# A change to a kernel

A Trainium2 kernel in Tile for eight cores. Each change is traced through the code before it is run; then its result is given, and at the end why.

## The inputs

From the reference program:

~~~python
kernel_name = 'mk_prb_d1_jaxref_r8_114a4e'
~~~

The reference program's inputs, by name, type and shape, before any split over the cores:

~~~text
L0_attn_x: bfloat16 [4, 512, 256]
L0_attn_wq: bfloat16 [256, 2048]
L0_attn_w_down: bfloat16 [256, 128]
L0_attn_w_up: bfloat16 [128, 4096]
L0_attn_wo: bfloat16 [2048, 256]
L0_ffn_gate_w: bfloat16 [8, 256]
L0_ffn_w1: bfloat16 [8, 256, 176]
L0_ffn_w2: bfloat16 [8, 176, 256]
L0_ffn_w3: bfloat16 [8, 256, 176]
L0_ffn_sw1: bfloat16 [256, 176]
L0_ffn_sw2: bfloat16 [176, 256]
L0_ffn_sw3: bfloat16 [256, 176]
~~~

## The kernel

This version passes the check below.

~~~python
import numpy as np
import ml_dtypes
import concourse.bass as bass
import concourse.tile as tile
from concourse import mybir
from concourse.masks import make_identity
from concourse.kernels.custom_comms.operand import get_peer_info
from concourse.libnrt import ArmIdentity
BF = mybir.dt.bfloat16
F32 = mybir.dt.float32
U32 = mybir.dt.uint32
ACTF = mybir.ActivationFunctionType
ALU = mybir.AluOpType
ET = mybir.EngineType
def input_shard_spec():
    return {
        "L0_attn_x": (("core_a", "core_b"), None, None),
        "L0_attn_wq": (None, "hbm"),
        "L0_attn_w_up": (None, "hbm"),
        "L0_attn_wo": ("hbm", None),
        "L0_ffn_w1": ("hbm", None, None),
        "L0_ffn_w3": ("hbm", None, None),
        "L0_ffn_w2": ("hbm", None, None),
        "L0_ffn_sw1": (None, "hbm"),
        "L0_ffn_sw3": (None, "hbm"),
        "L0_ffn_sw2": ("hbm", None),
    }
def rope_tables():
    inv = 1.0 / 10000.0 ** (np.arange(0, 128, 2, dtype=np.float32) / np.float32(128))
    ang = np.arange(512, dtype=np.float32)[:, None] * inv[None, :].astype(np.float32)
    cos = np.cos(ang).T
    sin = np.sin(ang).T
    cos = np.concatenate([cos, cos], 0).astype(ml_dtypes.bfloat16)
    sin = np.concatenate([sin, sin], 0).astype(ml_dtypes.bfloat16)
    return np.ascontiguousarray(np.stack([cos, sin, -sin], 1))
def kernel(tc, ins, outs):
    nc = tc.nc
    x = ins["L0_attn_x"]
    out = outs[0]
    pid = nc.vector.partition_id()
    cs_dram = nc.inline_tensor(rope_tables(), name="rope_cs")
    from contextlib import ExitStack
    with ExitStack() as st:
        cpool = st.enter_context(tc.sbuf_pool(name="const", bufs=1))
        wpool = st.enter_context(tc.sbuf_pool(name="weights", bufs=1))
        apool = st.enter_context(tc.sbuf_pool(name="acts", bufs=1))
        rpool = st.enter_context(tc.sbuf_pool(name="rope", bufs=2))
        ppool = st.enter_context(tc.sbuf_pool(name="probs", bufs=2))
        opool = st.enter_context(tc.sbuf_pool(name="onorm", bufs=3))
        psp = st.enter_context(tc.psum_pool(name="ps", bufs=8))
        def smt():
            return psp.tile([128, 512], F32, name="bank")
        x_sb = apool.tile([128, 4, 256], BF, name="x_sb")
        xv = x.rearrange("b (i p) d -> p (b i) d", p=128)
        nc.sync.dma_start(x_sb[:, 0:2, :], xv[:, 0:2, :])
        nc.scalar.dma_start(x_sb[:, 2:4, :], xv[:, 2:4, :])
        wd = wpool.tile([128, 2, 128], BF, name="wd")
        nc.sync.dma_start(wd[:], ins["L0_attn_w_down"].rearrange("(p k) c -> p k c", k=2))
        gw_sb = wpool.tile([8, 256], BF, name="gw_sb")
        nc.sync.dma_start(gw_sb[:], ins["L0_ffn_gate_w"][:, :])
        wup = wpool.tile([128, 8, 2, 128], BF, name="wup")
        nc.sync.dma_start(wup[:].rearrange("p h s c -> p (h s c)"), ins["L0_attn_w_up"][:, :])
        wq = wpool.tile([128, 2, 1024], BF, name="wq")
        nc.sync.dma_start(wq[:], ins["L0_attn_wq"].rearrange("(p k) c -> p k c", k=2))
        cs = wpool.tile([128, 3, 512], BF, name="cs")
        nc.sync.dma_start(cs[:], cs_dram[:, :, :])
        w1 = wpool.tile([128, 4, 2, 176], BF, name="w1")
        w3 = wpool.tile([128, 4, 2, 176], BF, name="w3")
        sw1 = wpool.tile([128, 2, 88], BF, name="sw1")
        sw3 = wpool.tile([128, 2, 88], BF, name="sw3")
        nc.sync.dma_start(w1[:], ins["L0_ffn_w1"].rearrange("e (p k) h -> p e k h", k=2))
        nc.sync.dma_start(w3[:], ins["L0_ffn_w3"].rearrange("e (p k) h -> p e k h", k=2))
        nc.sync.dma_start(sw1[:], ins["L0_ffn_sw1"].rearrange("(p k) h -> p k h", k=2))
        nc.sync.dma_start(sw3[:], ins["L0_ffn_sw3"].rearrange("(p k) h -> p k h", k=2))
        wo = wpool.tile([128, 8, 256], BF, name="wo")
        nc.sync.dma_start(wo[:], ins["L0_attn_wo"].rearrange("(h p) d -> p h d", p=128))
        w2 = wpool.tile([128, 7, 256], BF, name="w2")
        w2f = ins["L0_ffn_w2"].rearrange("e h d -> (e h) d")
        sw2 = ins["L0_ffn_sw2"]
        nc.gpsimd.memset(w2[:, 6, :], 0.0)
        nc.sync.dma_start(w2[:, 0:5, :], w2f[0:640, :].rearrange("(j p) d -> p j d", p=128))
        nc.sync.dma_start(w2[0:64, 5, :], w2f[640:704, :])
        nc.sync.dma_start(w2[64:128, 5, :], sw2[0:64, :])
        nc.sync.dma_start(w2[0:24, 6, :], sw2[64:88, :])
        scr = cpool.tile([128, 2], F32, name="scr")
        nc.vector.memset(scr[:], 1.0)
        nc.scalar.activation(scr[:, 0:1], scr[:, 1:2], ACTF.Sqrt)
        ident = cpool.tile([128, 128], BF, name="ident")
        make_identity(nc, ident[:])
        warm = cpool.tile([128, 512], BF, name="warm")
        nc.gpsimd.memset(warm[:], 0.0)
        wps = smt()
        def warmup(n):
            for _ in range(n):
                nc.tensor.matmul(wps[:], lhsT=warm[:, 0:128], rhs=warm[:], start=True, stop=True)
        warmup(3)
        ones = cpool.tile([128, 128], BF, name="ones")
        nc.vector.memset(ones[:], 1.0)
        iota8 = cpool.tile([128, 8], F32, name="iota8")
        nc.gpsimd.iota(iota8[:], pattern=[[1, 8]], base=0, channel_multiplier=0, allow_small_or_imprecise_dtypes=True)
        iown = cpool.tile([128, 4], F32, name="iown")
        nc.vector.tensor_copy(iown[:], iota8[:, bass.ds((pid % 2) * 4, 4)])
        ckv1 = apool.tile([128, 4, 129], BF, name="ckv1")
        nc.vector.memset(ckv1[:, :, 128:129], 1.0)
        def tr_x(src, dst, eng):
            v = src[:].rearrange("p i (d k) -> p i k d", k=2)
            for h in range(2):
                ps = smt()
                pb = ps[:].bitcast(BF)[:, 0:512].rearrange("p (k t) -> p k t", k=2)
                for i in range(2):
                    for k in range(2):
                        nc.tensor.transpose(pb[:, k, i * 128 : (i + 1) * 128], v[:, 2 * h + i, k, :], ident[:])
                eng[h](dst[:, :, h * 256 : h * 256 + 256], pb)
        xT = apool.tile([128, 2, 512], BF, name="xT")
        tr_x(x_sb, xT, [nc.scalar.copy, nc.scalar.copy])
        warmup(4)
        stats = apool.tile([128, 4, 6], F32, name="stats")
        mv = apool.tile([128, 4, 2], F32, name="mv")
        for i in range(4):
            nc.vector.bn_stats(stats[:, i, :], x_sb[:, i, :])
            nc.vector.bn_aggr(mv[:, i, :], stats[:, i, :])
        vare = apool.tile([128, 4], F32, name="vare")
        nc.vector.tensor_scalar(vare[:], mv[:, :, 1], 1e-5, None, ALU.add)
        sd = apool.tile([128, 4], F32, name="sd")
        nc.scalar.activation(sd[:], vare[:], ACTF.Sqrt)
        rstd = apool.tile([128, 4], F32, name="rstd")
        nc.vector.reciprocal(rstd[:], sd[:])
        xn = apool.tile([128, 4, 256], BF, name="xn")
        for i in range(4):
            nc.vector.tensor_scalar(xn[:, i, :], x_sb[:, i, :], mv[:, i, 0:1], rstd[:, i : i + 1], ALU.subtract, ALU.mult)
        scr2 = cpool.tile([128, 1], F32, name="scr2")
        nc.scalar.activation(scr2[:], sd[:, 0:1], ACTF.Exp, scale=-1.0)
        xnT = apool.tile([128, 2, 512], BF, name="xnT")
        tr_x(xn, xnT, [nc.vector.tensor_copy, nc.vector.tensor_copy])
        gwT = apool.tile([128, 2, 8], BF, name="gwT")
        gps = smt()
        gpb = gps[:].bitcast(BF)[:, 0:16].rearrange("p (k e) -> p k e", k=2)
        gv = gw_sb[:].rearrange("e (d k) -> e k d", k=2)
        for k in range(2):
            nc.tensor.transpose(gpb[:, k, :], gv[:, k, :], ident[0:8, 0:8])
        nc.vector.tensor_copy(gwT[:], gpb)
        lps = smt()
        for k in range(2):
            nc.tensor.matmul(lps[:, 32:40], lhsT=ones[:], rhs=gwT[:, k, :], start=(k == 0), stop=(k == 1))
        for i in range(4):
            for k in range(2):
                nc.tensor.matmul(
                    lps[:, i * 8 : i * 8 + 8], lhsT=xT[:, k, i * 128 : (i + 1) * 128], rhs=gwT[:, k, :], start=(k == 0), stop=(k == 1)
                )
        mG = apool.tile([128, 4, 8], F32, name="mG")
        nc.vector.tensor_tensor(
            mG[:], lps[:, 32:40].unsqueeze(1).to_broadcast([128, 4, 8]), mv[:, :, 0:1].to_broadcast([128, 4, 8]), ALU.mult
        )
        lg = apool.tile([128, 4, 8], F32, name="lg")
        nc.vector.tensor_tensor(lg[:], lps[:, 0:32].rearrange("p (i e) -> p i e", e=8), mG[:], ALU.subtract)
        lg2 = apool.tile([128, 4, 8], F32, name="lg2")
        nc.vector.tensor_tensor(lg2[:], lg[:], rstd[:].unsqueeze(2).to_broadcast([128, 4, 8]), ALU.mult)
        eg = apool.tile([128, 4, 8], F32, name="eg")
        nc.scalar.activation(eg[:], lg2[:], ACTF.Exp, scale=-1.0)
        nc.vector.tensor_scalar(eg[:], eg[:], 1.0, None, ALU.add)
        sg = apool.tile([128, 4, 8], F32, name="sg")
        nc.vector.reciprocal(sg[:], eg[:])
        mx = apool.tile([128, 4, 8], F32, name="mx")
        mi = apool.tile([128, 4, 8], U32, name="mi")
        for i in range(4):
            nc.vector.max(mx[:, i, :], sg[:, i, :])
            nc.vector.max_index(mi[:, i, :], mx[:, i, :], sg[:, i, :])
        mif = apool.tile([128, 4, 2], F32, name="mif")
        nc.vector.tensor_copy(mif[:], mi[:, :, 0:2])
        den = apool.tile([128, 4], F32, name="den")
        nc.vector.scalar_tensor_tensor(den[:], mx[:, :, 0], 1e-20, mx[:, :, 1], ALU.add, ALU.add)
        rden = apool.tile([128, 4], F32, name="rden")
        nc.vector.reciprocal(rden[:], den[:])
        wts = apool.tile([128, 4, 2], F32, name="wts")
        nc.vector.scalar_tensor_tensor(
            wts[:], mx[:, :, 0:2], 1.25, rden[:].unsqueeze(2).to_broadcast([128, 4, 2]), ALU.mult, ALU.mult
        )
        eq = apool.tile([128, 4, 2, 4], F32, name="eq")
        nc.vector.tensor_tensor(
            eq[:], iown[:].unsqueeze(1).unsqueeze(1).to_broadcast([128, 4, 2, 4]), mif[:].unsqueeze(3).to_broadcast([128, 4, 2, 4]), ALU.is_equal
        )
        nc.vector.tensor_tensor(eq[:], eq[:], wts[:].unsqueeze(3).to_broadcast([128, 4, 2, 4]), ALU.mult)
        cown = apool.tile([128, 4, 4], F32, name="cown")
        nc.vector.tensor_tensor(cown[:], eq[:, :, 0, :], eq[:, :, 1, :], ALU.add)
        ckvT = apool.tile([128, 512], BF, name="ckvT")
        ps = smt()
        for k in range(2):
            nc.tensor.matmul(ps[:], lhsT=wd[:, k, :], rhs=xnT[:, k, :], start=(k == 0), stop=(k == 1))
        nc.scalar.copy(ckvT[:], ps[:])
        wk = wpool.tile([128, 4, 2, 2, 64], BF, name="wk")
        for s in range(2):
            nc.gpsimd.tensor_copy(wk[:, :, s], wup[:, :, 0, :].rearrange("p (g a) (c s) -> p g s a c", g=4, s=2)[:, :, s])
        wqv = wq[:].rearrange("p k (g c s) -> p k g s c", g=4, s=2)
        cos_b = cs[:, 0:1, :].to_broadcast([128, 2, 512])
        sin_b = cs[:, 1:3, :]
        rot_all = apool.tile([128, 4, 2, 2, 512], BF, name="rot_all")
        kr_all = rot_all[:, :, 0]
        qr_all = rot_all[:, :, 1]
        def rope(g, w, mm):
            raw = rpool.tile([128, 2, 512], BF, name="raw", bufs=4)
            for h in range(2):
                ps = smt()
                mm(ps, h)
                nc.scalar.copy(raw[:, h, :], ps[:])
            A = rpool.tile([128, 2, 512], BF, name="A", bufs=3)
            B = rpool.tile([128, 2, 512], BF, name="B", bufs=3)
            nc.vector.tensor_tensor(A[:], raw[:], cos_b, ALU.mult)
            (nc.vector if g == 0 else nc.gpsimd).tensor_tensor(B[:], raw[:], sin_b, ALU.mult)
            nc.vector.tensor_tensor(rot_all[:, g, w], A[:], B[:, ::-1, :], ALU.add)
        def proj(g):
            def mmq(ps, h):
                for k in range(2):
                    nc.tensor.matmul(ps[:], lhsT=wqv[:, k, g, h, :], rhs=xnT[:, k, :], start=(k == 0), stop=(k == 1))
            def mmk(ps, h):
                nc.tensor.matmul(ps[:], lhsT=wk[:, g, h].rearrange("p a c -> p (a c)"), rhs=ckvT[:], start=True, stop=True)
            rope(g, 1, mmq)
            rope(g, 0, mmk)
        proj(0)
        ps = smt()
        cb = ps[:].bitcast(BF)[:, 0:512].rearrange("p (i c) -> p i c", c=128)
        for i in range(4):
            nc.tensor.transpose(cb[:, i, :], ckvT[:, i * 128 : (i + 1) * 128], ident[:])
        nc.scalar.copy(ckv1[:, :, 0:128], cb)
        gt = apool.tile([128, 4, 896], BF, name="gt")
        nc.gpsimd.memset(gt[:, :, 792:896], 0.0)
        def moe_up(i, c):
            segs = (0, 1) if c == 0 else (2, 3)
            ts = slice(i * 128, (i + 1) * 128)
            hu = []
            for wt, swt in ((w1, sw1), (w3, sw3)):
                ps = smt()
                hu.append(ps)
                for k in range(2):
                    nc.tensor.matmul(
                        ps[:, 0:352].rearrange("p (e h) -> p e h", e=2),
                        lhsT=xnT[:, k, ts],
                        rhs=wt[:, segs[0] : segs[0] + 2, k, :],
                        start=(k == 0),
                        stop=(k == 1),
                    )
                if c == 1:
                    for k in range(2):
                        nc.tensor.matmul(ps[:, 352:440], lhsT=xnT[:, k, ts], rhs=swt[:, k, :], start=(k == 0), stop=(k == 1))
            hps, ups = hu
            width = 352 if c == 0 else 440
            th = opool.tile([128, 440], F32, name="th", bufs=2)
            nc.scalar.activation(th[:, 0:width], hps[:, 0:width], ACTF.Tanh, scale=0.5)
            sl = opool.tile([128, 440], BF, name="sl")
            nc.vector.scalar_tensor_tensor(sl[:, 0:width], th[:, 0:width], 1.0, hps[:, 0:width], ALU.add, ALU.mult)
            for n, e in enumerate(segs):
                nc.vector.scalar_tensor_tensor(
                    gt[:, i, e * 176 : e * 176 + 176],
                    ups[:, n * 176 : n * 176 + 176],
                    cown[:, i, e : e + 1],
                    sl[:, n * 176 : n * 176 + 176],
                    ALU.mult,
                    ALU.mult,
                )
            if c == 1:
                nc.vector.scalar_tensor_tensor(gt[:, i, 704:792], ups[:, 352:440], 0.5, sl[:, 352:440], ALU.mult, ALU.mult)
        gT = apool.tile([128, 7, 512], BF, name="gT")
        def gtr(m):
            w = 128
            ps = smt()
            pb = ps[:].bitcast(BF)[:, 0:512]
            for i in range(4):
                nc.tensor.transpose(pb[0:w, i * 128 : (i + 1) * 128], gt[:, i, m * 128 : m * 128 + w], ident[:])
            (nc.scalar.copy if m % 2 or m > 3 else nc.vector.tensor_copy)(gT[0:w, m, :], pb[0:w, :])
        wvT = wpool.tile([128, 8, 128], BF, name="wvT")
        wvo = wpool.tile([128, 8, 256], BF, name="wvo")
        def wvo_tr():
            ps = smt()
            pb = ps[:].bitcast(BF).rearrange("p (h l) -> p h l", h=8)
            for h in range(8):
                nc.tensor.transpose(pb[:, h, :], wup[:, h, 1, :], ident[:])
            nc.vector.tensor_copy(wvT[:], pb)
        def wvo_mm(g):
            ps = smt()
            pv = ps[:].rearrange("p (b d) -> p b d", d=256)
            for h in range(2):
                nc.tensor.matmul(pv[:, h, :], lhsT=wvT[:, g * 2 + h, :], rhs=wo[:, g * 2 + h, :], start=True, stop=True)
            nc.scalar.copy(wvo[:, g * 2 : g * 2 + 2, :], pv)
        oT = apool.tile([128, 8, 512], BF, name="oT")
        ri_all = apool.tile([128, 4, 4, 2], F32, name="ri_all")
        SCALE = 128.0 ** -0.5
        pts = [None] * 4
        POFF = [0, 512, 1024, 896]
        def scores(g):
            pt = ppool.tile([128, 2, 1280], BF, name="pt")
            pts[g] = pt
            for js in ((0,), (1, 3), (2,)):
                scs = [smt(), smt()]
                o0 = POFF[js[0]]
                n = 0
                for j in js:
                    w = 512 - 128 * j
                    for s in range(2):
                        for a in range(2):
                            pr = slice(a * 64, a * 64 + 64)
                            nc.tensor.matmul(
                                scs[a][:, n : n + w],
                                lhsT=kr_all[pr, g, s, j * 128 : (j + 1) * 128],
                                rhs=qr_all[pr, g, s, j * 128 : 512],
                                start=(s == 0),
                                stop=(s == 1),
                            )
                    n += w
                for a in range(2):
                    nc.scalar.activation(pt[:, a, o0 : o0 + n], scs[a][:, 0:n], ACTF.Exp, scale=SCALE)
                for j in js:
                    dg = pt[:, :, POFF[j] : POFF[j] + 128]
                    nc.gpsimd.affine_select(dg, dg, pattern=[[0, 2], [1, 128]], compare_op=ALU.is_ge, fill=0.0, base=0, channel_multiplier=-1)
        def attv(g, i):
            pt = pts[g]
            av = smt()
            for a in range(2):
                for j in range(i + 1):
                    c0 = POFF[j] + (i - j) * 128
                    nc.tensor.matmul(
                        av[:, a * 129 : a * 129 + 129],
                        lhsT=pt[:, a, c0 : c0 + 128],
                        rhs=ckv1[:, j, :],
                        start=(j == 0),
                        stop=(j == i),
                    )
            avv = av[:, 0:258].rearrange("p (a c) -> p a c", c=129)
            ri = ri_all[:, g, i, :]
            nc.vector.reciprocal(ri, avv[:, :, 128])
            on = opool.tile([128, 2, 128], BF, name="on")
            nc.vector.tensor_tensor(on[:], avv[:, :, 0:128], ri.unsqueeze(2).to_broadcast([128, 2, 128]), ALU.mult)
            ab = av[:].bitcast(BF)[:, 768:1024].rearrange("p (a t) -> p a t", a=2)
            for a in range(2):
                nc.tensor.transpose(ab[:, a, :], on[:, a, :], ident[:])
            nc.scalar.copy(oT[:, 2 * g : 2 * g + 2, i * 128 : (i + 1) * 128], ab)
        base = apool.tile([128, 4, 256], F32, name="base")
        part = apool.tile([128, 4, 256], BF, name="part")
        pos = [None] * 4
        def out_a(i):
            po = smt()
            pos[i] = po
            ts = slice(i * 128, (i + 1) * 128)
            for m in range(7):
                w = 128
                nc.tensor.matmul(po[:, 0:256], lhsT=gT[0:w, m, ts], rhs=w2[0:w, m, :], start=(m == 0), stop=(m == 6))
        def out_base(i):
            nc.vector.scalar_tensor_tensor(base[:, i, :], x_sb[:, i, :], 0.5, pos[i][:, 0:256], ALU.mult, ALU.add)
        def out_b(i):
            po = smt()
            ts = slice(i * 128, (i + 1) * 128)
            for h in range(8):
                nc.tensor.matmul(po[:, 0:256], lhsT=oT[:, h, ts], rhs=wvo[:, h, :], start=(h == 0), stop=(h == 7))
            nc.vector.tensor_tensor(part[:, i, :], base[:, i, :], po[:, 0:256], ALU.add)
        def safe_attention():
            with tc.For_i(0, 4) as g:
                with tc.For_i(0, 4) as i:
                    ql = opool.tile([128, 2, 128], BF, name="ql")
                    nc.vector.tensor_copy(ql[:], qr_all[:, bass.ds(g, 1), :, bass.ds(i * 128, 128)].rearrange("p o s t -> p (o s) t"))
                    kl = opool.tile([128, 2, 512], BF, name="kl")
                    nc.vector.tensor_copy(kl[:], kr_all[:, bass.ds(g, 1), :, :].rearrange("p o s t -> p (o s) t"))
                    sc = smt()
                    av = smt()
                    for a in range(2):
                        pr = slice(a * 64, a * 64 + 64)
                        for s in range(2):
                            nc.tensor.matmul(
                                sc[:],
                                lhsT=ql[pr, s, :],
                                rhs=kl[pr, s, :],
                                start=(s == 0),
                                stop=(s == 1),
                            )
                        sf = rpool.tile([128, 512], F32, name="sf")
                        nc.vector.tensor_tensor(sf[:], sc[:], negm[:, bass.ds(384 - i * 128, 512)], ALU.add)
                        nm = opool.tile([128, 1], F32, name="nm")
                        nc.vector.reduce_max(nm[:], sf[:], axis=mybir.AxisListType.X)
                        nc.vector.tensor_scalar(nm[:], nm[:], -SCALE, None, ALU.mult)
                        pf = opool.tile([128, 512], BF, name="pf")
                        nc.scalar.activation(pf[:], sf[:], ACTF.Exp, bias=nm[:], scale=SCALE)
                        tb = sc[:].bitcast(BF)
                        for j in range(4):
                            nc.tensor.transpose(tb[:, j * 128 : (j + 1) * 128], pf[:, j * 128 : (j + 1) * 128], ident[:])
                        pT = opool.tile([128, 512], BF, name="pT")
                        nc.vector.tensor_copy(pT[:], tb[:, 0:512])
                        for j in range(4):
                            nc.tensor.matmul(
                                av[:, 0:129], lhsT=pT[:, j * 128 : (j + 1) * 128], rhs=ckv1[:, j, :], start=(j == 0), stop=(j == 3)
                            )
                        rs = opool.tile([128, 1], F32, name="rs")
                        nc.vector.reciprocal(rs[:], av[:, 128:129])
                        o1 = opool.tile([128, 128], BF, name="o1")
                        nc.vector.tensor_scalar(o1[:], av[:, 0:128], rs[:], None, ALU.mult)
                        ob = av[:].bitcast(BF)[:, 768:896]
                        nc.tensor.transpose(ob, o1[:], ident[:])
                        nc.vector.tensor_copy(oT[:, bass.ds(g * 2 + a, 1), bass.ds(i * 128, 128)].rearrange("p o t -> p (o t)"), ob)
        proj(1)
        scores(0)
        moe_up(0, 0)
        proj(2)
        moe_up(0, 1)
        scores(1)
        for i in range(4):
            attv(0, i)
        moe_up(1, 0)
        proj(3)
        moe_up(1, 1)
        scores(2)
        wvo_tr()
        for i in range(4):
            attv(1, i)
        moe_up(2, 0)
        moe_up(2, 1)
        wvo_mm(0)
        wvo_mm(1)
        wvo_mm(2)
        wvo_mm(3)
        scores(3)
        negm = cpool.tile([128, 896], F32, name="negm")
        nc.gpsimd.memset(negm[:], 0.0)
        nc.gpsimd.affine_select(negm[:], negm[:], pattern=[[-1, 896]], compare_op=ALU.is_ge, fill=-1e37, base=384, channel_multiplier=1)
        moe_up(3, 0)
        for i in range(4):
            attv(2, i)
        moe_up(3, 1)
        gtr(0)
        gtr(1)
        for i in range(4):
            attv(3, i)
        gtr(2)
        gtr(3)
        gtr(4)
        gtr(5)
        gtr(6)
        rif = ri_all[:].rearrange("p a b c -> p (a b c)")
        rcl = apool.tile([128, 32], F32, name="rcl")
        nc.vector.tensor_scalar(rcl[:], rif, 1e-25, 1e25, ALU.max, ALU.min)
        bad = apool.tile([128, 32], BF, name="bad")
        nc.vector.tensor_tensor(bad[:], rcl[:], rif, ALU.not_equal)
        bps = smt()
        nc.tensor.matmul(bps[0:1, 0:32], lhsT=ones[:, 0:1], rhs=bad[:], start=True, stop=True)
        flag = apool.tile([1, 1], mybir.dt.int32, name="flag")
        nc.vector.reduce_max(flag[:], bps[0:1, 0:32], axis=mybir.AxisListType.X)
        for i in range(4):
            out_a(i)
        with tc.manual_schedule(engines={ET.DVE}):
            unsafe = nc.values_load(flag[0:1, 0:1], min_val=0, max_val=128)
            with tc.If(unsafe > 0):
                safe_attention()
            for i in range(4):
                out_base(i)
            for i in range(4):
                out_b(i)
        recv = apool.tile([128, 8, 1024], BF, name="recv")
        fin = apool.tile([128, 4, 4, 256], BF, name="fin")
        outv = out.rearrange("b (i p) d -> p i b d", p=128)
        with tc.collective(replica_groups=[list(range(8))], shared_outs=[recv[:]], sems=4) as cc:
            sems = cc.sems
            by_logical = {ArmIdentity(k, n=128).logical: ArmIdentity(k, n=128) for k in range(128)}
            for arm in tc.SwitchCoreId([ET.Pool, ET.DVE, ET.SP], n=128):
                r = arm.logical % 8
                home = arm.logical - r
                if r == 0:
                    total = 0
                    for q in range(1, 8):
                        total += get_peer_info(by_logical[home + q].pa, arm.pa).peer_dma_mask.bit_count()
                    cc.wait_entry_barrier(synchronizes=[recv[:]])
                    rv = recv[:].rearrange("p (b s) c -> p s b c", s=2)
                    for i in range(4):
                        cs_ = slice(i * 256, i * 256 + 256)
                        cc.wait_inc(sems[i], total, acquire=[recv[:, :, cs_]])
                        nc.vector.tensor_tensor(fin[:, i, 0, :], part[:, i, :], recv[:, 1, cs_], ALU.add)
                        nc.vector.tensor_tensor(fin[:, i, 1, :], recv[:, 2, cs_], recv[:, 3, cs_], ALU.add)
                        nc.sync.dma_start(outv[:, i, 0:2], fin[:, i, 0:2])
                        nc.vector.tensor_tensor(fin[:, i, 2:4, :], rv[:, 0, 2:4, cs_], rv[:, 1, 2:4, cs_], ALU.add)
                        nc.sync.dma_start(outv[:, i, 2:4], fin[:, i, 2:4])
                else:
                    to = get_peer_info(arm.pa, by_logical[home].pa)
                    for i in range(4):
                        cc.remote_dma(
                            recv[:, r, i * 256 : i * 256 + 256],
                            part[:, i, :],
                            remote_sem=sems[i],
                            pid=to.peer_pid,
                            routing_id=to.peer_routing_id,
                            dma_engine_mask=to.peer_dma_mask,
                        )
~~~

## The check

Each version is built for the chip and then run in the instruction-level simulator with its race detector on. The run must end, and the outputs must be finite and agree with the reference within bounds. A version can fail by a data race, a semaphore race, a deadlock, NaN or inf, wrong values, a read of memory that it has not written, or a refusal by the build. The simulator fills memory that was never written with NaN and refuses most reads of bytes that still belong to an earlier tile. Tile gives a tile its slot at its first write; tiles of one tag take their slots in the order in which the code first writes them, while other ready work may be reordered; a deadlock over slots is found when the kernel is built.

## Change 1, to the kernel above

~~~diff
--- before.py
+++ after.py
@@ -47,9 +47,12 @@
         rpool = st.enter_context(tc.sbuf_pool(name="rope", bufs=2))
         ppool = st.enter_context(tc.sbuf_pool(name="probs", bufs=2))
         opool = st.enter_context(tc.sbuf_pool(name="onorm", bufs=3))
-        psp = st.enter_context(tc.psum_pool(name="ps", bufs=8))
+        psp = st.enter_context(tc.psum_pool(name="ps", bufs=5))
+        psm = st.enter_context(tc.psum_pool(name="psm", bufs=3))
         def smt():
             return psp.tile([128, 512], F32, name="bank")
+        def fill():
+            return psm.tile([128, 512], F32, name="fbank")
         x_sb = apool.tile([128, 4, 256], BF, name="x_sb")
         xv = x.rearrange("b (i p) d -> p (b i) d", p=128)
         nc.sync.dma_start(x_sb[:, 0:2, :], xv[:, 0:2, :])
@@ -261,7 +264,7 @@
         gT = apool.tile([128, 7, 512], BF, name="gT")
         def gtr(m):
             w = 128
-            ps = smt()
+            ps = fill()
             pb = ps[:].bitcast(BF)[:, 0:512]
             for i in range(4):
                 nc.tensor.transpose(pb[0:w, i * 128 : (i + 1) * 128], gt[:, i, m * 128 : m * 128 + w], ident[:])
@@ -269,13 +272,13 @@
         wvT = wpool.tile([128, 8, 128], BF, name="wvT")
         wvo = wpool.tile([128, 8, 256], BF, name="wvo")
         def wvo_tr():
-            ps = smt()
+            ps = fill()
             pb = ps[:].bitcast(BF).rearrange("p (h l) -> p h l", h=8)
             for h in range(8):
                 nc.tensor.transpose(pb[:, h, :], wup[:, h, 1, :], ident[:])
             nc.vector.tensor_copy(wvT[:], pb)
         def wvo_mm(g):
-            ps = smt()
+            ps = fill()
             pv = ps[:].rearrange("p (b d) -> p b d", d=256)
             for h in range(2):
                 nc.tensor.matmul(pv[:, h, :], lhsT=wvT[:, g * 2 + h, :], rhs=wo[:, g * 2 + h, :], start=True, stop=True)
@@ -312,7 +315,7 @@
                     nc.gpsimd.affine_select(dg, dg, pattern=[[0, 2], [1, 128]], compare_op=ALU.is_ge, fill=0.0, base=0, channel_multiplier=-1)
         def attv(g, i):
             pt = pts[g]
-            av = smt()
+            av = fill()
             for a in range(2):
                 for j in range(i + 1):
                     c0 = POFF[j] + (i - j) * 128
@@ -392,39 +395,39 @@
                         ob = av[:].bitcast(BF)[:, 768:896]
                         nc.tensor.transpose(ob, o1[:], ident[:])
                         nc.vector.tensor_copy(oT[:, bass.ds(g * 2 + a, 1), bass.ds(i * 128, 128)].rearrange("p o t -> p (o t)"), ob)
+        moe_up(0, 0)
         proj(1)
         scores(0)
-        moe_up(0, 0)
+        moe_up(0, 1)
         proj(2)
-        moe_up(0, 1)
+        moe_up(1, 0)
         scores(1)
         for i in range(4):
             attv(0, i)
-        moe_up(1, 0)
+        moe_up(1, 1)
         proj(3)
-        moe_up(1, 1)
+        moe_up(2, 0)
         scores(2)
         wvo_tr()
         for i in range(4):
             attv(1, i)
-        moe_up(2, 0)
         moe_up(2, 1)
         wvo_mm(0)
         wvo_mm(1)
         wvo_mm(2)
         wvo_mm(3)
+        moe_up(3, 0)
         scores(3)
         negm = cpool.tile([128, 896], F32, name="negm")
         nc.gpsimd.memset(negm[:], 0.0)
         nc.gpsimd.affine_select(negm[:], negm[:], pattern=[[-1, 896]], compare_op=ALU.is_ge, fill=-1e37, base=384, channel_multiplier=1)
-        moe_up(3, 0)
         for i in range(4):
             attv(2, i)
         moe_up(3, 1)
+        for i in range(4):
+            attv(3, i)
         gtr(0)
         gtr(1)
-        for i in range(4):
-            attv(3, i)
         gtr(2)
         gtr(3)
         gtr(4)
~~~

### Trace

1. Hunks in order.
- Pools: `psp` drops from `bufs=8` to `bufs=5`; a new `psm` has `bufs=3`, and `fill()` returns `[128, 512]` F32 under the name `fbank`.
- `gtr`, `wvo_tr`, `wvo_mm`: `ps` moves from tag `bank` to tag `fbank`.
- `attv`: `av` moves to `fbank`.
- - Main sequence: most of the `moe_up` calls shift earlier, `moe_up(3, 0)` precedes `scores(3)`, and the `attv(3, i)` loop precedes `gtr(0)` and `gtr(1)`.
- Untouched but still on `bank`: `wps`, `tr_x`, `gps`, `lps`, the `ckvT` and `cb` tiles, `rope`, `moe_up`, `scores`, `out_a`, `out_b`, `bps`, and `sc` and `av` in `safe_attention`.

2. Space. A `[128, 512]` F32 tile is 512 × 4 = 2048 bytes per partition, one PSUM bank. The pools take 5 + 3 = 8 banks, which matches the 8 banks that the Trainium skill (PSUM page) gives. No SBUF pool changes. The total fits exactly.

3. Does every tile moved to `fbank` fit its bank and have one writer before its reader?
- `gtr`: 512 BF columns, 1024 bytes, written by four transposes before the copy.
- `wvo_tr`: 8 × 128 BF = 2048 bytes, a full bank, written by eight transposes.
- `wvo_mm`: 2 × 256 F32, a full bank, each half its own `start=True, stop=True` product.
- `attv`: columns 0..257 F32 (bytes 0..1031), and `ab` at BF columns 768..1023 (bytes 1536..2047), disjoint.
The engines are TensorE writing and VectorE or ScalarE reading, all legal on PSUM. Closed.

4. Does `fbank` with three slots lock up among the fillers? Each filler holds one tile. `attv(g, i)` writes `av`, reads it by `nc.vector.reciprocal(ri, avv[:, :, 128])`, makes `on`, transposes back into the same `av`, then `nc.scalar.copy(oT...)`. Nothing in that chain needs a second `fbank` tile. First trip: `attv(0, 0)`, `attv(0, 1)` and `attv(0, 2)` take three slots; `attv(0, 3)` waits for the copy of `attv(0, 0)`. Middle: `wvo_tr` needs `wup` and `ident` only, then releases after one copy. Last: `gtr(6)` waits for the copy of `gtr(3)`. Each wait ends on work ahead of it. No cycle here.

5. Moved `moe_up` calls: are their inputs written? `moe_up(0, 0)` now stands just after `gt` and the helper definitions. It reads `xnT`, `w1`, `w3` and `cown`, all written earlier in the code; `gt`'s padding memset covers columns 792..895, apart from the columns written by `moe_up` (0..791). All eight pairs `(0,0) (0,1) (1,0) (1,1) (2,0) (2,1) (3,0) (3,1)` still appear once, and all stand before `gtr(0)`, so `gt` is full before its transposes.

6. Moved `attv(3, i)`: it reads `pts[3]`, written by `scores(3)` above it. The `pt` tag has two slots. `scores(2)` takes the slot of `pts[0]` after the four `attv(0, i)`; `scores(3)` takes that of `pts[1]` after the four `attv(1, i)`. Both predecessors are still earlier in the code. Closed.

7. Tag `bank` with five slots in the first half. `wps` is held until `warmup(4)`, whose last matmul follows `tr_x(x_sb, xT, ...)`. That `tr_x` takes two tiles, each released by a ScalarE copy, so three are live at most. `lps` is live alongside `gps`, which is released by the `gwT` copy. `moe_up` holds two tiles until the `gt` writes. Its `cown` comes from `lps` through a VectorE chain with no further `bank` tile. `scores` holds a pair until the Exp. `rope` holds one at a time, though several may overlap. Each holder waits only on earlier tiles. No lock here.

8. Tag `bank` at the end, where tiles live longest. In code order the first writes are `bps`, then four of `out_a`, then those inside the `If`.
- `bps` is read by `nc.vector.reduce_max(flag[:], bps[0:1, 0:32], ...)` and then freed.
- `out_a(i)` does `po = smt()` and `pos[i] = po`. Its reader is `out_base(i)`: `nc.vector.scalar_tensor_tensor(base[:, i, :], x_sb[:, i, :], 0.5, pos[i][:, 0:256], ...)`. Until that runs, the slot is held.
For i = 0, 1, 2, 3 this occupies four slots. With `bps` freed, one of the five remains.

9. What is first written next? `with tc.If(unsafe > 0): safe_attention()`. Its body takes `sc = smt()` and `av = smt()`, both still of tag `bank`. `sc` is written by the score matmuls for a = 0 and takes the fifth slot. `av` is first written by `nc.tensor.matmul(av[:, 0:129], ...)`. Can `sc` be freed before that? The loop `for a in range(2)` writes `sc` again for a = 1, after `av` was written for a = 0, so `sc` and `av` are live together. The body needs two slots: 4 + 2 = 6 against 5.

10. Could an `out_base` run earlier and release a `pos` slot? The lines sit in `with tc.manual_schedule(engines={ET.DVE})`, and the four `out_base(i)` calls follow the `If` there. They are VectorE instructions, so the written order puts them behind the body of the `If`. The body is also one unit for the scheduler, which does not interleave outside instructions with it. So `av` waits for a release of `pos[0]`, that release waits for `out_base(0)`, and `out_base(0)` stands behind the body containing `av`.

11. Is the body skipped when `unsafe` is 0? The slots are allotted while the program is scheduled, and the instructions in the branch must be placed whatever the flag will be at run time. A tame input does not remove the need.

12. Could some `out_a` tile instead take its slot later than `sc`? Tiles of one tag are first written in code order, so all four `pos` tiles precede `sc`. With the former eight slots, 4 + 2 = 6 fitted, which agrees with that version building.

13. Remaining place: `out_b` takes `bank` tiles after the four `out_base` calls and would find slots once those are free. The collective tail is not changed.

14. Weighing. The `fbank` traffic, the reordering and the bank total all close. The fault is a cycle over `bank` slots: four `pos` tiles held across a branch that needs two more, in a pool of five. It rests on printed lines, does not depend on data or timing, and would be met when the kernel is built, before any simulated access. The forecast is a deadlock over slots.

Verdict before the run: it deadlocks (chance of passing: 4 in 100).

### Result

The version deadlocked.

~~~text
concourse.bass_interp.DeadlockException: Deadlock detected!
Tile bank_1000 (needed by I-971, BassTileConditionalBlock from kernel.py::449) is waiting for a slot of tag 'bank' (without tag= or offset=, a tile's tag is its name) of pool 'ps' (bufs=5); only 4 of that tag's slots are held (by bank_923, bank_931, bank_939, bank_947), but this control-flow block can't start until as many are free as its body uses.
If the tiles on a line above must be live at the same time, raise bufs= for their tag or give some of them another tag.
Core 0, ins I-1052, InstTensorScalarPtr from kernel.py::349 deadlocked waiting for instruction I-971, BassTileConditionalBlock from kernel.py::449 to start in instruction I-1052
Core 0, ins I-1053, InstTensorScalarPtr from kernel.py::349 deadlocked waiting for instruction I-1052, InstTensorScalarPtr from kernel.py::349 to start in instruction I-1053
Core 0, ins I-1054, InstTensorScalarPtr from kernel.py::349 deadlocked waiting for instruction I-1053, InstTensorScalarPtr from kernel.py::349 to start in instruction I-1054
Core 0, ins I-1057, InstMatmult from kernel.py::354 deadlocked waiting for instruction I-1026, InstTensorCopy from kernel.py::397 to complete in instruction I-1057
Core 0, ins I-1057, InstMatmult from kernel.py::354 deadlocked waiting for instruction I-1017, InstMatmult from kernel.py::388 to start in instruction I-1057
Core 0, ins I-1058, InstMatmult from kernel.py::354 deadlocked waiting for instruction I-1026, InstTensorCopy from kernel.py::397 to complete in instruction I-1058
Core 0, ins I-1058, InstMatmult from kernel.py::354 deadlocked waiting for instruction I-1017, InstMatmult from kernel.py::388 to start in instruction I-1058
Core 0, ins I-1058, InstMatmult from kernels/tile_own_4886828fad0
~~~

## Trying a fix

Steps 8 to 10 found it: `bank_923`, `bank_931`, `bank_939`, `bank_947` are the four `pos` tiles, I-971 is the `If`, and I-1052 is `out_base`, behind it. `bank_1000` is likely `sc`. The message is cut. The body must need only one `bank` slot; `fbank` has room.

~~~diff
--- before.py
+++ after.py
@@ -362,5 +362,5 @@
                     nc.vector.tensor_copy(kl[:], kr_all[:, bass.ds(g, 1), :, :].rearrange("p o s t -> p (o s) t"))
                     sc = smt()
-                    av = smt()
+                    av = fill()
                     for a in range(2):
                         pr = slice(a * 64, a * 64 + 64)
~~~

The body then asks for one `bank` slot, and 4 + 1 = 5 fit. It asks for one of three `fbank` slots; the last `gtr` tiles free theirs by copies that do not depend on the branch. PSUM stays at 5 + 3 = 8 banks, and `out_b` finds slots after `out_base`. The remaining risk is a fault in the reordered main sequence that this build stop hid, which steps 5 to 7 make unlikely. Chance of passing: 92 in 100.

The patched version passed the check.

The run confirms that one `bank` slot for the body is enough, though not on a chip, where the patched version was not run, and it does not show that the branch was entered. The patch cures the fault for the check. "must need only one" is too strong: holding fewer `pos` tiles in `bank` would also serve. The fallback's `av` now competes with `attv` and `gtr` for `fbank`; moving `sc` there too would leave `bank` a spare slot.

## Why change 1 failed

The message states the deciding rule: this control-flow block cannot start until as many slots of tag `bank` are free as its body uses. With `out_base` ordered behind the block, the four `pos` slots cannot be freed first. In the kernel before the change, `bufs=8` protected these lines: four held tiles and two for the body made six of eight.

On a chip. The build stops while the instructions are being ordered, so no program exists and nothing reaches a chip.

The trace in hindsight. Steps 8 to 10 decided it. Step 7 is unproven in "`wps` is held until `warmup(4)`, whose last matmul follows `tr_x(x_sb, xT, ...)`. That `tr_x` takes two tiles, each released by a ScalarE copy, so three are live at most" only as a count of what can overlap: the later `tr_x(xn, xnT, ...)` and `gps` do not wait for `wps`; five slots still sufficed there, as the patched version shows. Step 7 is also false in "`lps` is live alongside `gps`": the first matmul into `lps` reads `gwT`, so it waits for the copy that is the last read of `gps`. The chain to `cown` is not VectorE alone, since `eg` comes from a ScalarE Exp, and of the two `moe_up` tiles only `ups` is held until the `gt` writes, because `hps` is last read for `sl`; none of this touches the verdict. Steps 9 and 10 pictured `sc` taking the fifth slot and `av` stalling inside the body; the message says that the block as a whole never starts, with the same shortage. The result bears out step 11: the build asked for the body's slots before any flag had a value.

To carry over. When a change shrinks a tag's `bufs` or makes more of its tiles live across a `tc.If`, add the slots held there by tiles that the body does not use to the slots of that tag that the body uses, whether or not it uses them at once. If the sum exceeds `bufs`, check that enough of the held ones can be released before the block starts, and by nothing ordered behind it.
